# A change to a kernel

A Trainium2 kernel in raw Bass for eight cores. Each change is traced through the code before it is run; then its result is given, and at the end why.

## The inputs

From the reference program:

~~~python
kernel_name = 'mk_vit_tower_d1_tok_img1024_r4_29ede4'
~~~

The reference program's inputs, by name, type and shape, before any split over the cores:

~~~text
x: float32 [32, 3, 256, 256]
L0_tok_scharr: float32 [2, 1, 3, 3]
L0_attn_Wq: float32 [256, 1024]
L0_attn_Wk: float32 [256, 1024]
L0_attn_Wv: float32 [256, 1024]
L0_attn_W_pre_th: float32 [16, 16]
L0_attn_W_post_th: float32 [16, 16]
L0_attn_mem_k: float32 [16, 4, 64]
L0_attn_mem_v: float32 [16, 4, 64]
L0_attn_head_scale_params: float32 [1, 16, 1, 1]
L0_attn_Wg: float32 [256, 1024]
L0_attn_bg: float32 [1024]
L0_attn_Wo: float32 [1024, 256]
L0_ffn_w1: float32 [256, 1024]
L0_ffn_b1: float32 [1024]
L0_ffn_w2: float32 [1024, 256]
L0_ffn_b2: float32 [256]
~~~

## The kernel

This version passes the check below. Parts that the changes do not touch are left out, as marked.

~~~python
from contextlib import ExitStack
import concourse.bass as bass
from concourse import mybir
F32 = mybir.dt.float32
ALU = mybir.AluOpType
ACT = mybir.ActivationFunctionType
AXIS = mybir.AxisListType
P = 128
GRAY = (0.2989, 0.587, 0.114)
LN_EPS = 1e-5
NORM_EPS = 1e-12
QK_SCALE = 10.0
# ... lines 13 to 22 stand in the diff
    2: (("cur", "softmax"), ("first", "dots1", 6, 16)),
    3: (("cur", "softmax"), ("first", "weights", 0), ("first", "first_k_rows", 1)),
# ... lines 25 to 63 left out
LAST_SCHEDULE = {
# ... lines 65 to 78 left out
    13: (("own", "own_norm", 0), ("cur", "softmax"), ("prev", "ffn_up", 0, 4), ("prev", "ffn_down", 0, 1)),
    14: (("cur", "softmax"), ("prev", "ffn_down", 1, 2), ("own", "own_xn_t", 0), ("prev", "add_output"),
        ("own", "own_b2", 0)),
# ... lines 82 to 92 stand in the diff
    def __call__(self, sem, events=1):
        self.seen[sem.name] = (sem, self.seen.get(sem.name, (sem, 0))[1] + events)
        return self.seen[sem.name][1]
    def peek(self, sem, events=1):
        return self.seen.get(sem.name, (sem, 0))[1] + events
def vit_layer(nc, x, scharr, Wq, Wk, Wv, W_pre, W_post, mem_k, mem_v, head_scale, Wg, bg, Wo, w1, b1, w2, b2, out):
    B, C, N, D = x.shape
    H, MEM, DH = mem_k.shape
    HD = H * DH
    KT = D // P
    TT = N // P
    FT = HD // P
    WF = w1.shape[1] // P
    J = MEM + N
    R = P // H
    NB = N // R
    NP = NB // 2
    J0 = MEM + P
    I1 = P - R
    REST = J - 2 * P
    assert H * R == P and TT == 2 and KT == 2 and 2 * DH == P and WF == FT == 8 and 0 < REST <= R
    def cols(b):
        return MEM + R * (b + 1)
# ... lines 116 to 122 stand in the diff
    def before(s, order):
        return (s - 1, order) if s else (NP - 1, ORDER)
# ... lines 125 to 138 left out
    with ExitStack() as ctx:
        def sb(name, shape):
            return ctx.enter_context(nc.sbuf_tensor(name, shape, F32))
        def sem(name):
            return ctx.enter_context(nc.semaphore(name))
# ... lines 144 to 150 left out
        ident = sb("ident", [P, P])
        bands = sb("bands", [P, 2, 3, P])
# ... lines 153 to 157 left out
        power = sb("power", [P, 1])
        x_in = sb("x_in", [P, C, TT, D])
        gray = sb("gray", [P, TT, D + 2])
        edge_hi = sb("edge_hi", [P, HD])
        edge_lo = sb("edge_lo", [P, 2, TT, P])
        h_new = sb("h_new", [P, TT, D])
        h_cur = sb("h_cur", [P, TT, D])
        h_mid = sb("h_mid", [P, TT, D])
# ... lines 166 to 174 left out
        dots0 = sb("dots0", [P, H, J0])
        dots1 = sb("dots1", [P, H, J])
        by_row = sb("by_row", [P, 2, 2, J])
# ... lines 178 to 181 left out
        pt0 = sb("pt0", [P, H, N])
        pt1 = sb("pt1", [P, H, N - I1])
# ... lines 184 to 188 left out
        root_q = sb("root_q", [P, TT, H])
# ... lines 190 to 193 left out
        neg_max = sb("neg_max", [P, 2, 2])
        total = sb("total", [P, 2, 2])
# ... lines 196 to 201 stand in the diff
        squares = {"q": wide, "k": heads_t}
        k_spread = x_in[:, 0, :, 0:P]
        sum_rows = {"q": x_in[:, 1, 0], "k": x_in[:, 1, 1]}
        mix_in = dots1[:, 7, 0:2 * H].rearrange("p (n h) -> p n h", h=H)
# ... lines 206 to 212 stand in the diff
        banks = [ctx.enter_context(nc.psum_tensor(f"bank{i}", [P, 512], F32)) for i in range(4)]
        score_ps = [ctx.enter_context(nc.psum_tensor(f"score_ps{i}", [P, 512], F32)) for i in range(2)]
        pt_ps = [ctx.enter_context(nc.psum_tensor(f"pt_ps{i}", [P, 512], F32)) for i in range(2)]
        loaded_pool = sem("loaded_pool")
        loaded_pe = sem("loaded_pe")
        loaded_wq = sem("loaded_wq")
# ... lines 219 to 231 stand in the diff
        const_dve = sem("const_dve")
        pool_step = sem("pool_step")
        act_step = sem("act_step")
        dve_step = sem("dve_step")
# ... lines 236 to 238 left out
        pe_act = [sem(f"bank{i}_full_for_act") for i in range(4)]
        pe_dve = [sem(f"bank{i}_full_for_dve") for i in range(4)]
        bank_free = [sem(f"bank{i}_free") for i in range(4)]
# ... lines 242 to 245 left out
        gray_ready = sem("gray_ready")
        halo_here = sem("halo_here")
        first_abs = sem("first_abs")
        abs_ready = sem("abs_ready")
        h_ready = sem("h_ready")
        h_mid_ready = sem("h_mid_ready")
        mv_ready = sem("mv_ready")
        rstd_ready = sem("rstd_ready")
        rstd_tile = sem("rstd_tile")
        xn_tile = sem("xn_tile")
        xn_ready = sem("xn_ready")
        sum_rows_ready = sem("sum_rows_ready")
        sums_ready = sem("sums_ready")
        k_root_ready = sem("k_root_ready")
        q_root_ready = sem("q_root_ready")
        k_rows_ready = sem("k_rows_ready")
        k_rows_free = sem("k_rows_free")
        dots_ready = sem("dots_ready")
# ... lines 264 to 273 left out
        by_row_here = [sem(f"by_row_here{i}") for i in range(2)]
# ... lines 275 to 283 left out
        mix_ready = sem("mix_ready")
        pt_full = [sem(f"pt_full{k}") for k in range(2)]
# ... lines 286 to 300 stand in the diff
                return [f"{step}.{part[0]}.{part[1]}"]
            return [f"{'first_' if whose == 'first' else ''}{step}.{n}" for n in range(*part)] if step in CHUNKS else []
# ... lines 303 to 309 left out
        BANK = {}
        def bank(u):
            return banks[BANK[u]]
        def run(prologue, background, core, after=None):
# ... lines 314 to 335 left out
        def load_halo(eng, image):
            for dx in range(3):
                lo, hi = max(0, 1 - dx), min(D, D + 1 - dx)
                eng.dma_start(halo[dx:dx + 3 * C - 2:3, :, lo:hi], image[:, P - 1:P + 1, lo + dx - 1:hi + dx - 1]
                              ).then_inc(halo_here, 16)
        @block.sync
        def _(sp):
            tally = Tally(sp)
            def prologue():
                for r in range(2):
                    sp.sem_inc(by_row_free[r], 1)
                with nc.allow_non_contiguous_dma(reason="weights of a few hundred words, once"):
                    sp.dma_start(dots1[:, 3, 0:18],
# ... lines 349 to 359 stand in the diff
                        sp.dma_start(dots1[0:H * MEM, 5 + e, 0:DH],
                                       mem_k.rearrange("h m d -> (h m) d")).then_inc(loaded_pool, 16)
                    for n, b in enumerate((bg, b1)):
                        sp.dma_start(bias_in[FT * n:FT * n + FT], b.rearrange("(f p) -> f p", p=P)).then_inc(loaded_pool, 16)
                    sp.dma_start(head_scale_all, head_scale.rearrange("a h b c -> (a b c h)").partition_broadcast(P)
                                   ).then_inc(loaded_pool, 16)
                    sp.dma_start(b2_sb[:], b2.partition_broadcast(P)).then_inc(loaded_pool, 16)
                    sp.wait_ge(first_gray, tally(first_gray))
                sp.dma_start(wv_sb[:], Wv.rearrange("(k p) n -> p k n", p=P)).then_inc(loaded_pe, 16)
                sp.dma_start(wo_sb[:], Wo.rearrange("(f p) n -> p f n", p=P)).then_inc(loaded_wo, 16)
# ... lines 370 to 383 stand in the diff
                    sp.dma_start(by_row[:, r, k, 0:n], src[i0:i0 + R, :, 0:n]).then_inc(by_row_here[r], 16)
            def background(step, i, lo=0, hi=1):
                if step == "load_x":
                    sp.wait_ge(halo_free, tally(halo_free))
                    load_halo(sp, x[i + 1])
                if step == "own_down":
                    sp.wait_ge(out_ready, tally(out_ready))
                    sp.dma_start(out[i, P * lo:P * lo + P], h_new[:, lo]).then_inc(out_stored, 16)
                if step == "add_output":
                    sp.wait_ge(out_ready, tally(out_ready))
# ... lines 394 to 400 stand in the diff
            run(prologue, background, core)
        @block.gpsimd
        def _(pool):
            tally = Tally(pool)
            def chain(ins):
                ins.then_inc(pool_step, 1)
                pool.wait_ge(pool_step, tally(pool_step))
            def make_gray():
# ... lines 409 to 414 left out
                pool.sem_inc(gray_ready, 1)
                pool.sem_inc(x_used, 1)
            def prologue():
# ... lines 418 to 447 stand in the diff
            def constants():
                pool.wait_ge(loaded_pool, tally(loaded_pool, 16 * (2 + 2 + 2 + 1 + 1)))
                pool.sem_inc(const_dve, 1)
                for n, mix in enumerate((pre_mix, post_mix)):
                    blocks = mix[:].rearrange("p (r h) -> p r h", h=H)
                    chain(pool.affine_select(out=blocks, in_=mix_in[:, n].unsqueeze(1).to_broadcast([P, R, H]), compare_op=ALU.is_ge,
                                             fill=0.0, base=0, pattern=[[-H, R], [0, H]], channel_multiplier=1))
                    chain(pool.affine_select(out=blocks, in_=blocks, compare_op=ALU.is_ge,
                                             fill=0.0, base=H - 1, pattern=[[H, R], [0, H]], channel_multiplier=-1))
                for e in range(2):
                    rows = slice(DH * e, DH * e + DH)
                    chain(pool.tensor_copy(head_scale_in[rows], head_scale_all[rows, e:H:2]))
                chain(pool.tensor_scalar(pre_mix[:], pre_mix[:], QK_SCALE, 1.0, ALU.mult, ALU.mult))
                pool.wait_ge(mv_ready, tally(mv_ready))
                mem = slice(0, H * MEM)
                chain(pool.tensor_scalar(total[mem, 0, 0:1], total[mem, 0, 0:1], NORM_EPS * NORM_EPS, 1.0, ALU.max, ALU.mult))
                chain(pool.tensor_tensor(total[mem, 0, 1:2], total[mem, 0, 0:1], power[mem, 0:1], ALU.pow))
                for e in range(2):
                    chain(pool.tensor_scalar(dots0[mem, 0, DH * e:DH * e + DH], dots1[mem, 5 + e, 0:DH], total[mem, 0, 1:2], 1.0,
                                             ALU.mult, ALU.mult))
                pool.sem_inc(const_pe, 1)
                pool.sem_inc(const_act, 1)
            def normalise_prepare(w, t0=0, t1=TT):
                pool.wait_ge(mv_ready, tally(mv_ready, t1 - t0))
# ... lines 472 to 474 left out
                chain(pool.tensor_tensor(sh, mv[:, w, t0:t1, 0], rs, ALU.mult))
                chain(pool.tensor_scalar(sh, sh, -1.0, 1.0, ALU.mult, ALU.mult))
# ... lines 477 to 483 stand in the diff
                                         root_k[:, t].unsqueeze(1).to_broadcast([P, R, H]), 1.0, 1.0, ALU.mult, ALU.mult))
            def mask_future(s, order):
                pool.wait_ge(scores_copied, tally(scores_copied))
                for k in range(2):
                    n = cols(2 * order[s] + k)
                    own = scores[:, s % 4, k, n - R:n]
                    pool.tensor_tensor(own, own, future[:], ALU.subtract if negated(order[s]) else ALU.add).then_inc(scores_ready, 1)
            def scale_rows(s, order):
# ... lines 492 to 495 left out
                pool.wait_ge(by_row_here[r], tally(by_row_here[r], 32))
                keys = by_row[:, r, :, MEM:n]
                ins = pool.tensor_tensor(keys, keys, k_rows[:, 0:n - MEM].unsqueeze(1).to_broadcast([P, 2, n - MEM]), ALU.mult)
# ... lines 499 to 503 left out
                pool.sem_inc(k_rows_free, 1)
            def core(s, order, first, last):
# ... lines 506 to 513 stand in the diff
                if s + AHEAD + 1 < NP or not last:
                    scale_rows(*later(s, AHEAD + 1, order))
            def background(step, i, lo=0, hi=1):
                if hurried(step, lo):
                    pool.wait_ge(mv_ready, tally(mv_ready))
                    rs = rstd[:, 0, lo:lo + 1]
                    chain(pool.tensor_scalar(rs, mv[:, 0, lo, 1:2], LN_EPS, 1.0, ALU.add, ALU.mult))
                    chain(pool.tensor_tensor(rs, rs, power[:], ALU.pow))
                    pool.sem_inc(rstd_tile, 1)
                if step == "own_norm" and lo == 0:
# ... lines 524 to 531 stand in the diff
                    pool.sem_inc(k_root_ready, 1)
                if step == "scale_wo":
# ... lines 534 to 576 left out
        def _(pe):
            tally = Tally(pe)
            holder = {}
            def take_bank(u):
                holder[BANK[u]] = u
                pe.wait_ge(bank_free[BANK[u]], tally(bank_free[BANK[u]]))
                return bank(u)
            def copied(u):
                if holder[BANK[u]] == u:
                    pe.wait_ge(bank_free[BANK[u]], tally.peek(bank_free[BANK[u]]))
# ... lines 587 to 595 left out
            def constants():
                pe.wait_ge(const_pe, tally(const_pe))
                ps = take_bank("mem_k.0")
                pe.transpose(ps[:, H * MEM:H * MEM + 2 * FT], bias_in, ident[0:2 * FT, 0:2 * FT])
                pe.transpose(ps[:, 0:H * MEM], dots0[0:H * MEM, 0, 0:P], ident[0:H * MEM, 0:H * MEM]
                             ).then_inc(pe_act[BANK["mem_k.0"]], 1)
# ... lines 602 to 654 left out
            def features(name, w, src, lo, hi):
                for u in range(lo, hi):
# ... lines 657 to 662 left out
                    mm.then_inc(pe_act[BANK[f"{name}.{u}"]], 1)
            def sums_of_squares(u, of, t0, t1):
                ps = take_bank(u)
                toks = slice(P * t0, P * t1)
                for half in range(2):
                    sel = head_sel[:, 2 - 2 * half:34 - 2 * half]
                    for g in range(4):
                        mm = pe.matmul(ps[32 * g:32 * g + 32, toks], sel, squares[of][:, 4 * half + g, toks],
                                       start=(half == 0), stop=(half == 1))
                mm.then_inc(pe_act[BANK[u]], 1)
            def turn_sums(u, of, t0, t1):
                pe.wait_ge(sum_rows_ready, tally(sum_rows_ready))
                ps = take_bank(u)
                for t in range(t0, t1):
                    mm = pe.transpose(ps[:, P * t:P * t + P], sum_rows[of][:, P * t:P * t + P], ident[:])
                mm.then_inc(pe_act[BANK[u]], 1)
            def transposes(u, dst_act):
                ps = take_bank(u)
                for c in range(KT):
# ... lines 682 to 694 stand in the diff
                if t == 0:
                    pe.wait_ge(mem_v_here, tally(mem_v_here, 16))
# ... lines 697 to 699 left out
                for n in range(2):
                    u = f"own_values.{n}"
                    ps = take_bank(u)
                    for f in range(FT // 2 * n, FT // 2 * (n + 1)):
                        for at, (vals, pt, i0, i1, o0) in enumerate(parts):
                            for e in range(2):
                                h = 2 * f + e
                                o = P * (f % (FT // 2)) + o0
                                mm = pe.matmul(ps[DH * e:DH * e + DH, o:o + i1 - i0], vals[:, DH * h:DH * h + DH], pt[:, h, i0:i1],
                                               start=(at == 0), stop=(at == len(parts) - 1))
                    mm.then_inc(pe_dve[BANK[u]], 1)
            def own_product(u, src, w, t, before_it):
                ps = take_bank(u)
                for f in range(FT):
                    if f % (FT // 2) == 0:
                        copied(f"{before_it}.{2 * f // FT}")
                    mm = pe.matmul(ps[:, 0:D], src[:, f, P * t:P * t + P], w[:, f, :], start=(f == 0), stop=(f == FT - 1))
                mm.then_inc(pe_dve[BANK[u]], 1)
            def background(step, i, lo=0, hi=1):
                if step == "own_values":
                    own_values(lo)
                if step == "own_project":
                    own_product(step, heads_t, wo_sb, lo, "own_values")
# ... lines 723 to 728 stand in the diff
                        mm = pe.transpose(ps[:, P * c:P * c + P], xn[:, lo, P * c:P * c + P], ident[:])
                    mm.then_inc(pe_act[BANK[u]], 1)
                if step == "own_up":
                    copied("own_xn_t")
                    for n, full_sem in enumerate((pe_act, pe_dve)):
                        u = f"own_up.{n}"
                        ps = take_bank(u)
                        for at in range(WF // 2):
                            f = WF // 2 * n + at
                            for c in range(KT):
                                mm = pe.matmul(ps[:, P * at:P * at + P], w1_sb[:, c, P * f:P * f + P], xn_t[:, c, P * lo:P * lo + P],
                                               start=(c == 0), stop=(c == KT - 1))
                        mm.then_inc(full_sem[BANK[u]], 1)
# ... lines 742 to 790 left out
                if step == "ffn_down":
# ... lines 792 to 796 left out
                    for t in range(lo, hi):
                        for f in range(WF):
                            mm = pe.matmul(ps[:, D * t:D * t + D], wide[:, f, P * t:P * t + P], w2_sb[:, f, :],
                                           start=(f == 0), stop=(f == WF - 1))
                    if hi == TT:
                        mm.then_inc(pe_dve[BANK["ffn_down"]], 1)
# ... lines 803 to 814 left out
                if step == "mem_k":
                    constants()
# ... lines 817 to 834 stand in the diff
                        pe.wait_ge(loaded, tally(loaded, 16))
                    copied(f"first_xn_t.{lo}")
                    u = f"{step}.{lo}.{hi}"
                    ps = take_bank(u)
                    for at in range(FT // 2):
                        f = FT // 2 * hi + at
                        for c in range(KT):
                            mm = pe.matmul(ps[:, P * at:P * at + P], (wq_sb if step == "first_q" else wk_sb)[:, c, P * f:P * f + P],
                                           xn_t[:, c, MEM + P * lo:MEM + P * lo + P], start=(c == 0), stop=(c == KT - 1))
                    mm.then_inc(pe_act[BANK[u]], 1)
# ... lines 845 to 850 left out
                if step == "first_k_rows":
                    pe.wait_ge(k_root_ready, tally(k_root_ready))
                    u = f"{step}.{lo}"
                    pe.transpose(take_bank(u)[:, 0:P], k_spread[:, lo, :], ident[:]).then_inc(pe_act[BANK[u]], 1)
                if step == "k_rows":
                    pe.wait_ge(k_root_ready, tally(k_root_ready))
                    ps = take_bank(step)
                    for t in range(TT):
                        mm = pe.transpose(ps[:, P * t:P * t + P], k_spread[:, t, :], ident[:])
                    mm.then_inc(pe_act[BANK[step]], 1)
                if step == "dots0":
# ... lines 862 to 868 stand in the diff
            tally = Tally(act)
            at = {}
            def full(u):
                act.wait_ge(pe_act[BANK[u]], tally(pe_act[BANK[u]]))
                return bank(u)
            def both(ins, u, ready):
                ins.then_inc(act_step, 1)
                act.wait_ge(act_step, tally(act_step))
                act.sem_inc(bank_free[BANK[u]], 1)
                act.sem_inc(ready, 1)
            def free(ins, u):
                ins.then_inc(bank_free[BANK[u]], 1)
            def halves(ps):
                return ps[:].rearrange("p (e n) -> p e n", e=2)
            def prologue():
# ... lines 884 to 886 left out
                    act.dma_start(x_in[:, :, t], x[0, :, P * t:P * t + P].rearrange("c p d -> p c d")).then_inc(first_x_here[t], 16)
                act.dma_start(wq_sb[:], Wq.rearrange("(k p) n -> p k n", p=P)).then_inc(loaded_wq, 16)
# ... lines 889 to 894 stand in the diff
                act.mul(half_bg[:], ps[:, H * MEM:H * MEM + FT], 0.5)
                act.copy(b1_sb[:], ps[:, H * MEM + FT:H * MEM + 2 * FT])
                for e in range(2):
                    rows = slice(DH * e, DH * e + DH)
                    src = ps[rows, 0:H * MEM].rearrange("p (f e m) -> p f e m", e=2, m=MEM)[:, :, e, :]
                    ins = act.copy(k_t[rows, :, 0:MEM], src)
                free(ins, "mem_k.0")
# ... lines 902 to 958 left out
            def background(step, i, lo=0, hi=1):
                if step == "own_norm" and lo == 0:
                    act.wait_ge(rstd_ready, tally(rstd_ready))
                    act.activation(xn[:, lo], h_new[:, lo], ACT.Identity, bias=shift[:, 0, lo:lo + 1], scale=rstd[:, 0, lo:lo + 1]
                                   ).then_inc(xn_ready, 1)
# ... lines 964 to 975 stand in the diff
                if step in ("first_q", "first_k"):
                    toks = slice(P * lo, P * lo + P)
                    fs = slice(FT // 2 * hi, FT // 2 * (hi + 1))
                    dst = q_t if step == "first_q" else k_t[:, :, MEM:J]
# ... lines 980 to 1007 left out
                if step == "softmax":
# ... lines 1009 to 1015 stand in the diff
                        u = f"first_dots1.{h}" if i is None else f"dots1.{h}"
                        ps = full(u)
                        ins = act.mul(dots1[:, h, :], ps[:, 0:J], root_q[:, 1, h:h + 1])
# ... lines 1019 to 1030 stand in the diff
                    both(act.copy(k_rows[:], ps[:, 0:N]), step, k_rows_ready)
                if step == "v":
                    for n in range(lo, hi):
# ... lines 1034 to 1047 left out
                        act.sem_inc(bank_free[BANK[u]], 1)
# ... lines 1049 to 1106 left out
            act.wait_ge(out_stored, tally(out_stored, 16 * (1 + TT)))
        @block.vector
        def _(dve):
            tally = Tally(dve)
            def full(u):
                dve.wait_ge(pe_dve[BANK[u]], tally(pe_dve[BANK[u]]))
                return bank(u)
            def make_first_gray(t):
                dve.wait_ge(first_x_here[t], tally(first_x_here[t], 16))
                inner = gray[:, t, 1:D + 1]
                dve.tensor_scalar(inner, x_in[:, 0, t], GRAY[0], None, ALU.mult).then_inc(dve_step, 1)
                for c in (1, 2):
                    dve.wait_ge(dve_step, tally(dve_step))
                    dve.scalar_tensor_tensor(out=inner, in0=x_in[:, c, t], scalar=GRAY[c], in1=inner, op0=ALU.mult, op1=ALU.add
                                             ).then_inc(dve_step, 1)
                dve.wait_ge(dve_step, tally(dve_step))
                dve.sem_inc(gray_ready, 1)
# ... lines 1124 to 1151 stand in the diff
                dve.scalar_tensor_tensor(out=dots0[mem, 1, 0:DH], in0=dots1[mem, 5, 0:DH], scalar=1.0,
                                         in1=dots1[mem, 5, 0:DH], op0=ALU.mult, op1=ALU.mult,
                                         accum_out=total[mem, 0, 0:1]).then_inc(mv_ready, 1)
            def views(s, order):
                p = order[s]
                return ([plan(2 * p + k) for k in range(2)],
                        [scores[:, s % 4, k, 0:cols(2 * p + k)] for k in range(2)],
                        [work[:, k, 0:cols(2 * p + k)] for k in range(2)])
# ... lines 1160 to 1226 left out
            def moments(w, src):
                for t in range(TT):
                    dve.bn_stats(stats[:, t, :], src[:, t]).then_inc(dve_step, 1)
                for t in range(TT):
                    dve.wait_ge(dve_step, tally(dve_step))
                    dve.bn_aggr(mv[:, w, t, :], stats[:, t, :]).then_inc(mv_ready, 1)
            def gate_heads(lo, hi):
                for g in range(lo, hi):
# ... lines 1235 to 1239 left out
                    dve.scalar_tensor_tensor(out=heads_t[:, fs, :], in0=gate_t[:, fs, :], scalar=1.0,
                                             in1=ps[:].rearrange("p (f n) -> p f n", n=N), op0=ALU.add, op1=ALU.mult
# ... lines 1242 to 1247 stand in the diff
                                      ).then_inc(xn_tile, 1)
                if step == "own_values":
                    for n in range(2):
# ... lines 1251 to 1255 left out
                        dve.scalar_tensor_tensor(out=heads_t[:, fs, own], in0=gate_t[:, fs, own], scalar=1.0,
                                                 in1=ps[:].rearrange("p (f n) -> p f n", n=P), op0=ALU.add, op1=ALU.mult
                                                 ).then_inc(bank_free[BANK[u]], 1)
                if step == "own_project":
# ... lines 1260 to 1262 left out
                    dve.tensor_tensor(h_new[:, lo], h_cur[:, lo], ps[:, 0:D], ALU.add).then_inc(dve_step, 1)
                    dve.wait_ge(dve_step, tally(dve_step))
                    dve.sem_inc(bank_free[BANK[step]], 1)
# ... lines 1266 to 1334 left out
        shape = (share, *a.shape[1:]) if name == "x" else a.shape
# ... lines 1336 to 1342 left out
~~~

## The check

Each version is built for the chip and then run in the instruction-level simulator with its race detector on. The run must end, and the outputs must be finite and agree with the reference within bounds. A version can fail by a data race, a semaphore race, a deadlock, NaN or inf, wrong values, a read of memory that it has not written, or a refusal by the build. The simulator fills memory that was never written with NaN and refuses most reads of bytes that still belong to an earlier tile.

## Change 1, to the kernel above

~~~diff
--- before.py
+++ after.py
@@ -13,10 +13,11 @@
 TOPK = 64
 MASKED = -1e30
 AHEAD = 2
-WARM_UP = 10
+WARM_UP = 13
 TAKEN = -3e38
 FIRST_SCHEDULE = {
-    0: (("cur", "softmax"), ("first", "first_k", 1, 0), ("first", "first_sum_q", 1), ("first", "first_k", 1, 1),
+    0: (("cur", "softmax"), ("first", "first_q", 1, 1), ("first", "first_k", 1, 0), ("first", "first_sum_q", 1),
+        ("first", "first_k", 1, 1),
         ("first", "first_turn_q", 1)),
     1: (("cur", "softmax"), ("first", "first_sum_k", 1), ("first", "dots1", 0, 4), ("first", "first_turn_k", 1),
         ("first", "dots1", 4, 6)),
@@ -82,11 +83,11 @@
     15: (("own", "own_up", 0), ("own", "own_down", 0), ("cur", "softmax")),
 }
 OWN_STEPS = ("own_values", "own_project", "own_norm", "own_xn_t", "own_b2", "own_up", "own_down")
-FIRST_STEPS = (("first_edges", 0), ("first_moments", 0), ("first_norm", 0), ("first_edges", 1), ("first_xn_t", 0),
-               ("first_moments", 1), ("first_q", 0, 0), ("first_q", 0, 1), ("first_norm", 1), ("first_k", 0, 0),
-               ("first_sum_q", 0), ("first_k", 0, 1), ("mem_k", 0), ("first_turn_q", 0), ("first_xn_t", 1),
-               ("first_sum_k", 0), ("first_q", 1, 0), ("first_turn_k", 0), ("dots0", 0, 8), ("first_k_rows", 0),
-               ("first_q", 1, 1))
+FIRST_STEPS = (("first_edges", 0, 0), ("first_edges", 0, 1), ("first_moments", 0), ("first_norm", 0), ("mem_norms",),
+               ("first_edges", 1, 0), ("first_edges", 1, 1), ("first_xn_t", 0), ("first_moments", 1), ("first_q", 0, 0),
+               ("first_norm", 1), ("zero_pt",), ("first_q", 0, 1), ("first_k", 0, 0), ("first_sum_q", 0), ("mem_k", 0),
+               ("first_k", 0, 1), ("first_turn_q", 0), ("dots0", 0, 4), ("first_sum_k", 0), ("dots0", 4, 8),
+               ("first_regroup",), ("first_turn_k", 0), ("first_k_rows", 0), ("first_xn_t", 1), ("first_q", 1, 0))
 class Tally:
     def __init__(self, eng):
         self.eng, self.seen = eng, {}
@@ -116,7 +117,7 @@
     ORDER = [p for n in range(NP // 2) for p in (NP - 1 - n, n)]
     LAST_ORDER = ORDER[:5] + [6, 4, 7, 2, 5, 3, 9, 11, 8, 10, 12]
     assert NP == 16 and sorted(LAST_ORDER) == sorted(ORDER)
-    FIRST_ORDER = [2, 6, 4, 3, 0, 5, 1, 15, 13, 14, 11, 12, 9, 10, 8, 7]
+    FIRST_ORDER = [6, 2, 4, 3, 0, 5, 1, 15, 13, 14, 11, 12, 9, 10, 8, 7]
     assert sorted(FIRST_ORDER) == sorted(ORDER) and FIRST_ORDER[-1] == ORDER[-1] and LAST_ORDER[:AHEAD + 2] == ORDER[:AHEAD + 2]
     def later(s, n, order):
         return ((s + n) % NP, order if s + n < NP else ORDER)
@@ -196,6 +197,9 @@
         inv_total = sb("inv_total", [P, 2, 2])
         halo = edge_hi[32:32 + 3 * C, 0:TT * D].rearrange("p (t d) -> p t d", t=TT)
         halo_w = edge_lo[32:32 + 3 * C]
+        halo_taps = dots1[32:32 + 3 * C, 3, 0:18].rearrange("p (k y x) -> p k y x", k=2, y=3)
+        halo_terms = dots1[32:32 + 3 * C, 9, 0:12].rearrange("p (t k x) -> p t k x", t=2, k=2)
+        gray_sel = dots1[:, 8, 0:3]
         halo_zone = edge_hi[32:64, 0:TT * D]
         warm = probs[:, 0].rearrange("p k j -> p (k j)")[:, 0:D]
         abs_v = wide[:, 0:2, :]
@@ -206,7 +210,6 @@
         head_scale_in = xn2_t[:, 0, 0:FT]
         head_scale_all = xn2_t[:, 0, H:2 * H]
         bias_in = dots1[0:2 * FT, 4, 0:P]
-        gray_w = dots1[:, 8, 0:1]
         roots = {"q": root_q, "k": root_k}
         v_rest = edge_hi[0:REST, :]
         pt_rest = edge_lo[0:REST].rearrange("p a b c -> p (a b c)")[:, 0:H * R].rearrange("p (h r) -> p h r", h=H)
@@ -219,13 +222,14 @@
         loaded_wo = sem("loaded_wo")
         loaded_wk = sem("loaded_wk")
         loaded_filters = sem("loaded_filters")
-        loaded_halo_w = sem("loaded_halo_w")
         halo_w_ready = sem("halo_w_ready")
         halo_free = sem("halo_free")
         taps_ready = sem("taps_ready")
-        bands_ready = sem("bands_ready")
+        bands_ready = [sem(f"bands_ready{k}") for k in range(2)]
+        products_ready = sem("products_ready")
         zeroed = sem("zeroed")
         warm_ready = sem("warm_ready")
+        ident_ready = sem("ident_ready")
         table_ready = sem("table_ready")
         const_pe = sem("const_pe")
         const_act = sem("const_act")
@@ -286,15 +290,15 @@
         pt_free = [sem(f"pt_free{k}") for k in range(2)]
         block = ctx.enter_context(nc.Block())
         ONE_BANK = ("project", "xn_t", "xn2_t", "sum_q", "sum_k", "turn_q", "turn_k", "k_rows", "own_project", "own_xn_t", "own_down")
-        TWO_BANKS = ("first_edges", "own_values", "own_up")
+        TWO_BANKS = ("own_values", "own_up")
         CHUNKS = ("values", "v", "gate", "edges", "q", "k", "dots1", "dots0", "ffn_up")
-        HALF_BANK = ("first_q", "first_k")
+        HALF_BANK = ("first_edges", "first_q", "first_k")
         TILE_BANK = ("mem_k", "first_xn_t", "first_sum_q", "first_sum_k", "first_turn_q", "first_turn_k", "first_k_rows")
         def units(whose, step, *part):
             if step in ONE_BANK or step == "ffn_down" and part[0] == 0:
                 return [step]
             if step in TWO_BANKS:
-                return [f"{step}.{n}" if whose == "own" else f"{step}.{part[0]}.{n}" for n in range(2)]
+                return [f"{step}.{n}" for n in range(2)]
             if step in TILE_BANK:
                 return [f"{step}.{part[0]}"]
             if step in HALF_BANK:
@@ -349,11 +353,6 @@
                                    scharr.rearrange("a b c d -> (a b c d)").partition_broadcast(P)).then_inc(loaded_filters, 16)
                     sp.wait_ge(zeroed, tally(zeroed))
                     load_halo(sp, x[0])
-                    for k in range(2):
-                        for t, dy, col in ((0, 2, P - 1), (1, 0, 0)):
-                            row = scharr[k, 0, dy:dy + 1, :]
-                            taps = bass.AP(row.tensor, row.offset, [[0, C], [1, 3], [1, 1]])
-                            sp.dma_start(halo_w[:, k, t, col:col + 1], taps).then_inc(loaded_halo_w, 16)
                     for n, w in enumerate((W_pre, W_post)):
                         sp.dma_start(mix_in[:, n, :], w).then_inc(loaded_pool, 16)
                     for e in range(2):
@@ -370,14 +369,14 @@
                 for dst, src in ((wg_sb, Wg), (w1_sb, w1)):
                     sp.dma_start(dst[:], src.rearrange("(k p) n -> p k n", p=P)).then_inc(loaded_pe, 16)
                 sp.dma_start(w2_sb[:], w2.rearrange("(k p) n -> p k n", p=P)).then_inc(loaded_pe, 16)
-            def regroup(s, order):
+            def regroup(s, order, ks=(0, 1)):
                 r = s % 2
                 p = order[s]
                 if new_tile(s, order):
-                    sp.wait_ge(dots_ready, tally(dots_ready))
+                    sp.wait_ge(dots_ready, tally(dots_ready, 2 if len(ks) == 1 else 1))
                 sp.wait_ge(by_row_free[r], tally(by_row_free[r]))
                 n = cols(2 * p + 1)
-                for k in range(2):
+                for k in ks:
                     b = 2 * p + k
                     src = dots0 if b < NB // 2 else dots1
                     i0 = R * (b % (NB // 2))
@@ -394,7 +393,8 @@
                     sp.dma_start(out[i - 1].rearrange("(t p) d -> p t d", p=P), out_sb[:]).then_inc(out_stored, 16)
             def core(s, order, first, last):
                 if s is None:
-                    for n in range(AHEAD + 2):
+                    regroup(0, order, (0,))
+                    for n in range(1, AHEAD + 2):
                         regroup(n, order)
                 elif s + AHEAD + 2 < NP or not last:
                     regroup(*later(s, AHEAD + 2, order))
@@ -418,30 +418,42 @@
                 chain(pool.memset(warm[:], 0.0))
                 pool.sem_inc(warm_ready, 1)
                 chain(pool.memset(halo_zone, 0.0))
-                chain(pool.memset(edge_lo[:], 0.0))
                 pool.sem_inc(zeroed, 1)
                 chain(pool.memset(table_warm[:], 0.0))
                 pool.sem_inc(table_ready, 1)
-                chain(pool.memset(gray[:], 0.0))
                 chain(pool.memset(dots1[:, 0:3, 0:P], 0.0))
                 for dy in range(3):
                     chain(pool.affine_select(out=dots1[:, dy, 0:P], in_=dots1[:, dy, 0:P], compare_op=ALU.not_equal,
                                              fill=1.0, base=1 - dy, pattern=[[-1, P]], channel_multiplier=1))
                 pool.sem_inc(taps_ready, 1)
-                chain(pool.memset(gray_w, GRAY[0]))
-                for c in (1, 2):
-                    chain(pool.affine_select(out=gray_w, in_=gray_w, compare_op=ALU.is_ge, fill=GRAY[c],
-                                             base=31 + 3 * c, pattern=[[0, 1]], channel_multiplier=-1))
-                pool.wait_ge(loaded_halo_w, tally(loaded_halo_w, 16 * 4))
-                chain(pool.tensor_scalar(halo_w, halo_w, dots1[32:32 + 3 * C, 8, 0:1], 1.0, ALU.mult, ALU.mult))
+                chain(pool.memset(edge_lo[:], 0.0))
+                for at in (0, D + 1):
+                    chain(pool.memset(gray[:, :, at:at + 1], 0.0))
+                chain(pool.memset(gray_sel, 0.0))
+                for c in range(C):
+                    chain(pool.affine_select(out=gray_sel, in_=gray_sel, compare_op=ALU.not_equal, fill=GRAY[c],
+                                             base=-(32 + 3 * c), pattern=[[-1, 3]], channel_multiplier=1))
+                pool.wait_ge(loaded_filters, tally(loaded_filters, 16))
+                for t, dy, col in ((0, 2, P - 1), (1, 0, 0)):
+                    chain(pool.tensor_tensor(halo_terms[:, t], halo_taps[:, :, dy, :],
+                                             gray_sel[32:32 + 3 * C].unsqueeze(1).to_broadcast([3 * C, 2, 3]), ALU.mult))
+                    chain(pool.tensor_tensor(halo_w[:, :, t, col:col + 1], halo_terms[:, t, :, 0:1], halo_terms[:, t, :, 1:2], ALU.add))
+                    chain(pool.tensor_tensor(halo_w[:, :, t, col:col + 1], halo_w[:, :, t, col:col + 1], halo_terms[:, t, :, 2:3], ALU.add))
                 pool.sem_inc(halo_w_ready, 1)
+                for dx in range(3):
+                    pool.wait_ge(products_ready, tally(products_ready, 3))
+                    band = bands[:, 1, dx, :]
+                    for dy in (1, 2):
+                        chain(pool.tensor_tensor(band, band, dots1[:, 8 + 2 * dx + dy, P:2 * P], ALU.add))
+                pool.sem_inc(bands_ready[1], 1)
                 for t in (ident[:], future[:], head_sel[:], xn_t[:, :, 0:MEM]):
                     chain(pool.memset(t, 0.0))
+                chain(pool.affine_select(out=ident[:], in_=ident[:], compare_op=ALU.not_equal, fill=1.0,
+                                         base=0, pattern=[[-1, P]], channel_multiplier=1))
+                pool.sem_inc(ident_ready, 1)
                 chain(pool.memset(power[:], -0.5))
                 for e in range(2):
                     chain(pool.memset(head_sel[DH * e:DH * e + DH, 2 + e:3 + e], 1.0))
-                chain(pool.affine_select(out=ident[:], in_=ident[:], compare_op=ALU.not_equal, fill=1.0,
-                                         base=0, pattern=[[-1, P]], channel_multiplier=1))
                 chain(pool.affine_select(out=future[:], in_=future[:], compare_op=ALU.is_ge, fill=MASKED,
                                          base=0, pattern=[[-H, R]], channel_multiplier=1))
                 constants()
@@ -477,7 +489,7 @@
                 pool.sem_inc(rstd_ready, 1)
             def inverse_root(norms):
                 chain(pool.tensor_scalar(norms, norms, NORM_EPS * NORM_EPS, 1.0, ALU.max, ALU.mult))
-                chain(pool.tensor_tensor(norms, norms, power[:].to_broadcast([P, H]), ALU.pow))
+                chain(pool.tensor_tensor(norms, norms, power[:].to_broadcast([P, norms.shape[-1]]), ALU.pow))
             def spread_root(t):
                 inverse_root(root_k[:, t])
                 chain(pool.tensor_scalar(k_spread[:, t].rearrange("p (r h) -> p r h", h=H),
@@ -506,8 +518,8 @@
                 if s is None:
                     scale_rows(0, order)
                     for n in range(AHEAD):
+                        mask_future(n, order)
                         scale_rows(n + 1, order)
-                        mask_future(n, order)
                     return
                 if s + AHEAD < NP or not last:
                     mask_future(*later(s, AHEAD, order))
@@ -524,8 +536,13 @@
                     normalise_prepare(0, lo, lo + 1)
                 if step == "first_turn_q":
                     pool.wait_ge(sums_ready, tally(sums_ready))
-                    inverse_root(root_q[:, lo])
-                    pool.sem_inc(q_root_ready, 1)
+                    if lo == 0:
+                        for hs in (slice(0, H // 2), slice(H // 2, H)):
+                            inverse_root(root_q[:, 0, hs])
+                            pool.sem_inc(q_root_ready, 1)
+                    else:
+                        inverse_root(root_q[:, lo])
+                        pool.sem_inc(q_root_ready, 1)
                 if step == "first_turn_k":
                     pool.wait_ge(sums_ready, tally(sums_ready))
                     spread_root(lo)
@@ -682,13 +699,13 @@
                     for t in range(TT):
                         mm = pe.transpose(ps[:, N * c + P * t:N * c + P * t + P], xn[:, t, P * c:P * c + P], ident[:])
                 mm.then_inc(dst_act[BANK[u]], 1)
-            def dots(name, t, heads, n):
+            def dots(name, t, heads, n, full_sem=pe_act):
                 ps = take_bank(name)
                 for at, h in enumerate(heads):
                     rows = slice(DH * (h % 2), DH * (h % 2) + DH)
                     mm = pe.matmul(ps[:, n * at:n * at + n], q_t[rows, h // 2, P * t:P * t + P], k_t[rows, h // 2, 0:n],
                                    start=True, stop=True)
-                mm.then_inc(pe_act[BANK[name]], 1)
+                mm.then_inc(full_sem[BANK[name]], 1)
             def own_values(t):
                 for k in range(2):
                     pe.wait_ge(pt_free[k], tally.peek(pt_free[k]))
@@ -723,6 +740,8 @@
                 if step in ("own_xn_t", "first_xn_t"):
                     here = xn_ready if step == "own_xn_t" and lo == 0 else xn_tile
                     pe.wait_ge(here, tally(here))
+                    if step == "first_xn_t" and lo == 0:
+                        pe.wait_ge(ident_ready, tally(ident_ready))
                     u = f"{step}.{lo}" if step == "first_xn_t" else step
                     ps = take_bank(u)
                     for c in range(KT):
@@ -817,18 +836,19 @@
                 if step == "weights":
                     pe.wait_ge(loaded_pe, tally(loaded_pe, 16 * 4))
                 if step == "first_edges":
-                    pe.wait_ge(gray_ready, tally(gray_ready))
-                    for k in range(2):
-                        u = f"{step}.{lo}.{k}"
-                        ps = take_bank(u)
-                        if lo == 0:
-                            pe.wait_ge(bands_ready, tally(bands_ready))
-                        for dx in range(3):
-                            pe.matmul(ps[:, 0:D], bands[:, k, dx, :], gray[:, lo, dx:dx + D], start=(dx == 0), stop=False)
-                        if lo == 0 and k == 0:
-                            pe.wait_ge(halo_w_ready, tally(halo_w_ready))
-                            pe.wait_ge(halo_here, tally(halo_here, 16 * 3))
-                        pe.matmul(ps[:, 0:D], halo_w[:, k, lo, :], halo[:, 1 - lo, :], start=False, stop=True).then_inc(pe_act[BANK[u]], 1)
+                    t, k = lo, hi
+                    u = f"{step}.{t}.{k}"
+                    ps = take_bank(u)
+                    if k == 0:
+                        pe.wait_ge(gray_ready, tally(gray_ready))
+                    if t == 0:
+                        pe.wait_ge(bands_ready[k], tally(bands_ready[k]))
+                    for dx in range(3):
+                        pe.matmul(ps[:, 0:D], bands[:, k, dx, :], gray[:, t, dx:dx + D], start=(dx == 0), stop=False)
+                    if t == 0 and k == 0:
+                        pe.wait_ge(halo_w_ready, tally(halo_w_ready))
+                        pe.wait_ge(halo_here, tally(halo_here, 16 * 3))
+                    pe.matmul(ps[:, 0:D], halo_w[:, k, t, :], halo[:, 1 - t, :], start=False, stop=True).then_inc(pe_act[BANK[u]], 1)
                 if step in ("first_q", "first_k"):
                     if lo == hi == 0:
                         loaded = loaded_wq if step == "first_q" else loaded_wk
@@ -862,7 +882,8 @@
                     for u in range(lo, hi):
                         copied(f"first_k.0.{u // 4}" if i is None else f"k.{u // 2}")
                         h = 4 * (u // 2) + u % 2
-                        dots(f"first_dots0.{u}" if i is None else f"dots0.{u}", 0, [h, h + 2], J0)
+                        dots(f"first_dots0.{u}" if i is None else f"dots0.{u}", 0, [h, h + 2], J0,
+                             pe_dve if i is None and u % 2 else pe_act)
             run(prologue, background, core, lambda: post_products(NP - 1, LAST_ORDER))
         @block.scalar
         def _(act):
@@ -889,6 +910,13 @@
                 act.dma_start(wk_sb[:], Wk.rearrange("(k p) n -> p k n", p=P)).then_inc(loaded_wk, 16)
                 act.wait_ge(table_ready, tally(table_ready))
                 act.activation(table_warm[:], table_warm[:], ACT.Exp)
+                act.wait_ge(taps_ready, tally(taps_ready))
+                act.wait_ge(loaded_filters, tally(loaded_filters, 16))
+                for dx in range(3):
+                    for dy in range(3):
+                        dst = dots1[:, 8 + 2 * dx + dy, P:2 * P] if dy else bands[:, 1, dx, :]
+                        at_tap = 9 + 3 * dy + dx
+                        act.mul(dst, dots1[:, dy, 0:P], dots1[:, 3, at_tap:at_tap + 1]).then_inc(products_ready, 1)
             def constants():
                 act.wait_ge(const_act, tally(const_act))
                 ps = full("mem_k.0")
@@ -964,12 +992,16 @@
                 if step == "mem_k":
                     constants()
                 if step == "first_edges":
-                    for k, dst in enumerate((h_new, h_mid)):
-                        u = f"{step}.{lo}.{k}"
-                        ins = act.activation(dst[:, lo], full(u)[:, 0:D], ACT.Abs, scale=0.5)
-                        both(ins, u, first_abs) if k == 1 else free(ins, u)
-                    if lo == TT - 1:
+                    u = f"{step}.{lo}.{hi}"
+                    ins = act.activation((h_new, h_mid)[hi][:, lo], full(u)[:, 0:D], ACT.Abs, scale=0.5)
+                    both(ins, u, first_abs) if hi == 1 else free(ins, u)
+                    if lo == hi == 1:
                         act.sem_inc(halo_free, 1)
+                if step == "first_regroup":
+                    act.wait_ge(dots_ready, tally(dots_ready, 2))
+                    b = 2 * FIRST_ORDER[0] + 1
+                    n = cols(b)
+                    act.dma_start(by_row[:, 0, 1, 0:n], dots0[R * b:R * b + R, :, 0:n]).then_inc(by_row_here[0], 16)
                 if step == "first_xn_t":
                     u = f"{step}.{lo}"
                     free(act.copy(xn_t[:, :, MEM + P * lo:MEM + P * lo + P], full(u)[:, 0:KT * P].rearrange("p (c n) -> p c n", c=KT)), u)
@@ -1009,7 +1041,7 @@
                     normalise_mix(at["slot"], at["order"])
                     if at["more"]:
                         exponentials(*later(at["slot"], 1, at["order"]))
-                if step in ("dots1", "dots0") and lo == 0:
+                if step in ("dots1", "dots0") and (lo == 0 or i is None and step == "dots0"):
                     act.wait_ge(q_root_ready, tally(q_root_ready))
                 if step == "dots1":
                     for h in range(lo, hi):
@@ -1019,12 +1051,14 @@
                         both(ins, u, dots_ready) if h == H - 1 else free(ins, u)
                 if step == "dots0":
                     for n in range(lo, hi):
+                        if i is None and n % 2:
+                            continue
                         u = f"first_dots0.{n}" if i is None else f"dots0.{n}"
                         ps = full(u)
                         h = 4 * (n // 2) + n % 2
                         for e in range(2):
                             ins = act.mul(dots0[:, h + 2 * e, :], ps[:, J0 * e:J0 * e + J0], root_q[:, 0, h + 2 * e:h + 2 * e + 1])
-                        both(ins, u, dots_ready) if n == 7 else free(ins, u)
+                        both(ins, u, dots_ready) if n == (6 if i is None else 7) else free(ins, u)
                 if step == "k_rows":
                     ps = full(step)
                     act.wait_ge(k_rows_free, tally(k_rows_free))
@@ -1124,28 +1158,22 @@
             def prologue():
                 dve.wait_ge(loaded_filters, tally(loaded_filters, 16))
                 dve.wait_ge(taps_ready, tally(taps_ready))
-                for k in range(2):
-                    for dy in range(3):
-                        for dx in range(3):
-                            tap = dots1[:, 3, 9 * k + 3 * dy + dx:9 * k + 3 * dy + dx + 1]
-                            band = bands[:, k, dx, :]
-                            if dy == 0:
-                                ins = dve.tensor_scalar(band, dots1[:, dy, 0:P], tap, None, ALU.mult)
-                            else:
-                                ins = dve.scalar_tensor_tensor(out=band, in0=dots1[:, dy, 0:P], scalar=tap, in1=band,
-                                                               op0=ALU.mult, op1=ALU.add)
-                            ins.then_inc(dve_step, 1)
-                        dve.wait_ge(dve_step, tally(dve_step, 3))
-                    dve.sem_inc(bands_ready, 1)
-                    if k == 0:
-                        make_first_gray(0)
-                make_first_gray(1)
+                for dy in range(3):
+                    for dx in range(3):
+                        tap = dots1[:, 3, 3 * dy + dx:3 * dy + dx + 1]
+                        band = bands[:, 0, dx, :]
+                        if dy == 0:
+                            ins = dve.tensor_scalar(band, dots1[:, dy, 0:P], tap, None, ALU.mult)
+                        else:
+                            ins = dve.scalar_tensor_tensor(out=band, in0=dots1[:, dy, 0:P], scalar=tap, in1=band,
+                                                           op0=ALU.mult, op1=ALU.add)
+                        ins.then_inc(dve_step, 1)
+                    dve.wait_ge(dve_step, tally(dve_step, 3))
+                dve.sem_inc(bands_ready[0], 1)
+                for t in range(TT):
+                    make_first_gray(t)
                 dve.sem_inc(x_used, 1)
                 dve.sem_inc(first_gray, 1)
-                for t in (pt0[:, :, 0:I1], pt1[:, :, 0:N - I1 - R]):
-                    dve.memset(t, 0.0).then_inc(dve_step, 1)
-                dve.wait_ge(dve_step, tally(dve_step, 2))
-                memory_norms()
             def memory_norms():
                 dve.wait_ge(const_dve, tally(const_dve))
                 mem = slice(0, H * MEM)
@@ -1242,6 +1270,28 @@
                                              ).then_inc(bank_free[BANK[u]], 1)
             def background(step, i, lo=0, hi=1):
                 own = slice(P * lo, P * lo + P)
+                if step == "mem_norms":
+                    memory_norms()
+                if step == "zero_pt":
+                    for t in (pt0[:, :, 0:I1], pt1[:, :, 0:N - I1 - R]):
+                        dve.memset(t, 0.0).then_inc(dve_step, 1)
+                    dve.wait_ge(dve_step, tally(dve_step, 2))
+                if step == "dots0" and i is None:
+                    dve.wait_ge(q_root_ready, tally(q_root_ready))
+                    for n in range(lo, hi):
+                        if n % 2 == 0:
+                            continue
+                        u = f"first_dots0.{n}"
+                        ps = full(u)
+                        h = 4 * (n // 2) + 1
+                        for e in range(2):
+                            ins = dve.tensor_scalar(dots0[:, h + 2 * e, :], ps[:, J0 * e:J0 * e + J0], root_q[:, 0, h + 2 * e:h + 2 * e + 1],
+                                                    None, ALU.mult)
+                        ins.then_inc(dve_step, 1)
+                        dve.wait_ge(dve_step, tally(dve_step))
+                        dve.sem_inc(bank_free[BANK[u]], 1)
+                    if hi == 8:
+                        dve.sem_inc(dots_ready, 1)
                 if hurried(step, lo):
                     dve.wait_ge(rstd_tile, tally(rstd_tile))
                     dve.tensor_scalar(xn[:, lo], h_new[:, lo], mv[:, 0, lo, 0:1], rstd[:, 0, lo:lo + 1], ALU.subtract, ALU.mult
~~~

### Trace

1. The diff, in order.
 - WARM_UP goes from 10 to 13, and `first_q 1 1` moves into FIRST_SCHEDULE slot 0.
 - FIRST_STEPS gains `mem_norms`, `zero_pt` and `first_regroup`. It splits `first_edges` and `dots0`, and moves `mem_k`, `first_xn_t 1` and others.
 - FIRST_ORDER starts 6, 2.
 - New views in dots1: halo_taps (row 3), halo_terms (row 9), gray_sel (row 8). gray_w goes.
 - Semaphores: loaded_halo_w goes, bands_ready becomes two, products_ready and ident_ready are added.
 - `first_edges` joins HALF_BANK.
 - SP: the halo tap DMAs go, and regroup takes `ks`.
 - Pool: the halo weights are built on chip, band 1 is summed here, and the identity moves earlier. The mask/scale order swaps, and q_root comes in halves.
 - PE: edges run per half, there is an ident wait, and odd dots0 units signal pe_dve.
 - ACT: band 1 products, edges per half, `first_regroup`, and even dots0 units only.
 - DVE: band 0 only in the prologue. The memsets of pt0 and pt1 and the call `memory_norms()` leave the prologue for `zero_pt` and `mem_norms`. Odd dots0 units move here.

2. Band products. ACT writes `bands[:, 1, dx, :]` for dy=0 and `dots1[:, 8 + 2*dx + dy, P:2*P]` for dy=1,2, so rows 9 to 14 and columns 128 to 255. Each of the nine increments products_ready. Pool waits 3, 6, 9, and ACT issues dx outermost. ScalarE is strict FIFO by the Trainium skill's PSUM page, and only this engine increments the semaphore, so each count covers its dx. Halo terms occupy row 9, columns 0 to 11, so they do not overlap.

3. Halo weights. halo_taps reads dots1 row 3, filled by the filters DMA, and Pool waits loaded_filters 16. With gray_sel on partitions 32 to 40, partition 32+3c+x selects GRAY[c] at column x: base -(32+3c), channel +1, column -1 is zero exactly there. edge_lo is cleared before halo_w is written. All operands are SBUF, legal on Pool.

4. gray. Pool now clears only columns 0 and D+1, and DVE writes 1 to D. PE waits gray_ready from DVE and, before the halo matmul, halo_w_ready from Pool. Do the earlier edge matmuls read cleared borders? For t=0, k=0 they wait bands_ready[0] (DVE) and gray_ready (DVE), neither of which follows Pool's border memset by itself. DVE's chain passes taps_ready, which Pool increments before the border memsets. So the first edge matmuls at dx=0 and dx=2 have no printed order after the border clear. That is a possible race, to be weighed later.

5. dots_ready and regroup. ACT increments after unit 6 and DVE after unit 7. SP and ACT each wait 2, and ACT's third increment (dots1) comes after its own wait of 2. by_row_here[0] receives 16 from SP and 16 from ACT, and Pool waits 32. For p=6, k=1, b=13: rows 104 to 111 of dots0, n=cols(13) on both queues. This closes.

6. mem_k and dots0. Units run mem_k.0, first_k.0.1, first_turn_q.0, first_dots0.0. PE's dots0.0 reads `k_t[rows, h // 2, 0:n]`, memory columns included, and asks only `copied("first_k.0.0")`. Whether its bank wait covers ACT's mem_k copy depends on the bank assignment, which is left out.

7. Removal of `memory_norms()` from the DVE prologue. Question: who still waits on it? Pool's prologue ends with `constants()`, unchanged. Inside it: `pool.sem_inc(const_dve, 1)`, then `pool.wait_ge(mv_ready, tally(mv_ready))`, which for Pool's first use is mv_ready ≥ 1. Before the change DVE's prologue gave that first increment through `accum_out=total[mem, 0, 0:1]).then_inc(mv_ready, 1)`.

8. Now DVE reaches it only at `("mem_norms",)`, the fifth FIRST_STEP. Before it on DVE stand `first_moments 0` and `first_norm 0`. The norm is the hurried branch: `dve.wait_ge(rstd_tile, tally(rstd_tile))`, value 1. The definition of hurried is left out. But PE's `first_xn_t` waits xn_tile, which only that DVE branch is printed to raise, so first_norm belongs to it.

9. rstd_tile is raised by Pool's background hurried branch: `pool.wait_ge(mv_ready, tally(mv_ready))`, arithmetic, `pool.sem_inc(rstd_tile, 1)`. Pool's tally has by then counted the wait in constants(), so this wait is mv_ready ≥ 2. Pool reaches it only after its prologue returns.

10. Values by hand. DVE `first_moments 0` gives mv_ready = 1, one tile, matching the default count of one in Pool's hurried wait (its body is left out). Pool's constants() wait of 1 is met by that increment. Pool then reads `total[mem, 0, 0:1]`, which memory_norms has not written, and, if that read is not refused, carries on through const_pe and const_act. Its next wait is mv_ready ≥ 2. DVE sits at rstd_tile ≥ 1. The second mv_ready increment would come from mem_norms or `first_moments 1`, both behind DVE's wait. Pool waits for DVE and DVE for Pool.

11. Could another increment break this? memory_norms waits const_dve, already raised, so that is not the obstacle. Other mv_ready increments, such as those from DVE's `moments`, come later still. If first_moments 0 raised nothing before Pool moved, Pool would stay in constants() and the cycle would be the same, only earlier. The outcome therefore does not hang on that left-out body unless it gave two increments.

12. `zero_pt` sits after mem_norms and is never reached. The q_root halves give two increments, each with matching waits on ACT and DVE at lo 0 and 4. That count closes.

13. Ranking. The border memset (step 4) and the mem_k copy (step 6) are possible races that depend on the schedule or on unseen lines. The Pool/DVE cycle holds on every schedule: Pool needs mv_ready 2, DVE needs rstd_tile 1. On the way Pool takes `total` before its writer, so a stop on unwritten or NaN data is the nearest rival. The forecast is a hang in the first image's prologue, with PE and ACT stalled behind first_xn_t.

Verdict before the run: it deadlocks (chance of passing: 6 in 100).

### Result

The version failed with a data race.

~~~text
RaceCondition: Single-core race (core 0)
READ(gray) without proper synchronization with prior op WRITE(gray) which is Pool instruction #14, but this READ is only synchronized with Pool instructions through #12.
Prior Instruction I-322 :  PL Memset wait:S[pool_step]>=8 out=[dt.float32@gray_set:[[516, 128], [258, 2]]] mode=Const constant=0  update:S[pool_step]++1
Current Instruction I-1098 :  PE Matmult wait:S[bands_ready0]>=1 out=[dt.float32@bank0_set:[[512, 128], [1, 256]]] in=[dt.float32@gray_set:[[516, 128], [1, 256]], dt.float32@bands_set:[[768, 128], [1, 128]]] start_tensor_calc=True stop_tensor_calc=False tile_size=(128, 128) tile_position=(0, 0) 
~~~

## Trying a fix

Step 4 found it: I-1098, waiting `bands_ready0` >= 1, reads gray; Pool #14 is I-322's border memset, beyond #12, where `taps_ready` rises. The borders must precede `taps_ready`. Orders lost likewise are mended: `mem_norms` (steps 7 to 11) and, likely, `mem_k.0` before `first_dots0.0` (step 6).

~~~diff
--- before.py
+++ after.py
@@ -84,5 +84,5 @@
 }
 OWN_STEPS = ("own_values", "own_project", "own_norm", "own_xn_t", "own_b2", "own_up", "own_down")
-FIRST_STEPS = (("first_edges", 0, 0), ("first_edges", 0, 1), ("first_moments", 0), ("first_norm", 0), ("mem_norms",),
+FIRST_STEPS = (("first_edges", 0, 0), ("first_edges", 0, 1), ("mem_norms",), ("first_moments", 0), ("first_norm", 0),
                ("first_edges", 1, 0), ("first_edges", 1, 1), ("first_xn_t", 0), ("first_moments", 1), ("first_q", 0, 0),
                ("first_norm", 1), ("zero_pt",), ("first_q", 0, 1), ("first_k", 0, 0), ("first_sum_q", 0), ("mem_k", 0),
@@ -426,8 +426,8 @@
                     chain(pool.affine_select(out=dots1[:, dy, 0:P], in_=dots1[:, dy, 0:P], compare_op=ALU.not_equal,
                                              fill=1.0, base=1 - dy, pattern=[[-1, P]], channel_multiplier=1))
+                for at in (0, D + 1):
+                    chain(pool.memset(gray[:, :, at:at + 1], 0.0))
                 pool.sem_inc(taps_ready, 1)
                 chain(pool.memset(edge_lo[:], 0.0))
-                for at in (0, D + 1):
-                    chain(pool.memset(gray[:, :, at:at + 1], 0.0))
                 chain(pool.memset(gray_sel, 0.0))
                 for c in range(C):
@@ -881,4 +881,6 @@
                 if step == "dots0":
                     for u in range(lo, hi):
+                        if i is None:
+                            copied("mem_k.0")
                         copied(f"first_k.0.{u // 4}" if i is None else f"k.{u // 2}")
                         h = 4 * (u // 2) + u % 2
~~~

Both border memsets now precede `taps_ready`, which DVE waits for before raising `bands_ready[0]`, so PE's reads follow them. `mem_norms` gives the first `mv_ready` count and needs only `const_dve`, raised before Pool's wait. `copied("mem_k.0")` uses a peek, so it shifts no count, and ACT's copy stands earlier. The risk is in left-out lines: bank assignment, the body of `first_moments`, and readers that the new order of steps exposes. Chance of passing: 66 in 100.

The patched version passed the check.

The run confirms that the patched version passes the check; it was not run on a chip. The `taps_ready` hunk cures the reported fault. The `mem_norms` and `copied("mem_k.0")` hunks rest partly on left-out lines, and neither was tested alone, so neither is proven needed. The patch puts DVE's `const_dve` wait before `first_moments 0`, so DVE starts that step only after Pool has entered `constants()` and raised `const_dve`.

## Why change 1 failed

The deciding rule comes from the message and from the Trainium skill's architecture page: engines run in parallel and are ordered only by semaphores. Before the change the full clear of `gray` ran ahead of `taps_ready`, so DVE's wait carried it on to PE. `halo_w_ready`, which would also cover the clear, is awaited only after the three band matmuls.

A chip has the same unordered pair and could multiply uncleared border bytes, whatever the usual timing (not run).

The trace in hindsight. Step 4 reached the fault: "the first edge matmuls at dx=0 and dx=2 have no printed order after the border clear". Step 13 went wrong by ranking it among "possible races that depend on the schedule". The detector reports a missing order, not an unlucky timing, and step 4 had already shown that no printed wait supplied one. In Pool's program order the clear also comes before `constants()`, whose `mv_ready` wait sets up the forecast hang, and PE's first edge matmul does not depend on `constants()`.

The Pool/DVE cycle of steps 7 to 11 follows from the printed waits if the left-out `hurried` and `first_moments` are as steps 8 and 10 take them. It is likely real, but no run showed it, since the first run stopped at the race. The patched version does not have it: `mem_norms` stands before `first_moments 0`, so the first `mv_ready` count again comes from `memory_norms()`. Step 6's open question is closed there too, by `copied("mem_k.0")` before the first `dots0` products.

To carry over. When a clear moves later on its engine, check which signal used to carry it to each reader on another engine, and whether the clear still precedes that signal. If no wait chain covers the pair, treat the race as certain for the detector once both have run, unless another error, such as a read of memory not yet written, stops the run first, and compare its place in program order with any later hang.
